# A change to a kernel

A Trainium2 kernel in raw Bass. Each change is traced through the code before it is run; then its result is given, and at the end why.

## The inputs

From the reference program:

~~~python
kernel_name = 'mk_gnn_ffn_d1_gnn_r16_3cc95a'
~~~

The reference program's inputs, by name, type and shape:

~~~text
x: float32 [625, 768]
src: int32 [10000]
dst: int32 [10000]
L0_gnn_W1: float32 [768, 768]
L0_gnn_b1: float32 [768]
L0_gnn_W2: float32 [768, 768]
L0_gnn_b2: float32 [768]
L0_ffn_ln1_g: float32 [768]
L0_ffn_ln1_b: float32 [768]
L0_ffn_ln2_g: float32 [768]
L0_ffn_ln2_b: float32 [768]
L0_ffn_Wq: float32 [12, 768, 64]
L0_ffn_Wk: float32 [12, 768, 64]
L0_ffn_Wv: float32 [12, 768, 64]
L0_ffn_Wp: float32 [768, 768]
L0_ffn_bp: float32 [768]
L0_ffn_Wg: float32 [768, 8]
L0_ffn_W1: float32 [8, 768, 3072]
L0_ffn_b1: float32 [8, 3072]
L0_ffn_W2: float32 [8, 3072, 768]
L0_ffn_b2: float32 [8, 768]
~~~

## The kernel

This version passes the check below. Parts that the changes do not touch are left out, as marked.

~~~python
from contextlib import ExitStack
import concourse.bass as bass
from concourse import mybir
F32 = mybir.dt.float32
F32R = mybir.dt.float32r
BF16 = mybir.dt.bfloat16
F16 = mybir.dt.float16
I32 = mybir.dt.int32
U32 = mybir.dt.uint32
ALU = mybir.AluOpType
ACT = mybir.ActivationFunctionType
AX = mybir.AxisListType.X
N, D = 625, 768
NE = 10000
H, HS = 12, 64
E, DF = 8, 3072
EPS = 1e-5
P = 125
C = N // P
HALF = 314
NP = 2 * HALF
DC = D // 128
HB = D // 2
PAIRS = H // 2
EC = NE // P
EU = 4
GROUPS = [8, 8, EC // EU - 16]
RADIX = 4096
CAP = 128
K_OVER = N // CAP
TILES = E + K_OVER
CH = 3 * D
FCH = DF // (CH // DC)
FW = CH // DC
JW = FW // 128
SCH = 2 * FCH
AHEAD = 3
SLOTS = 4
RAWS = 4
GNN1, GNN2, WQ, WK, WV, WP = range(6)
FRONT = 12
F_SLOTS, F_RAWS = 3, 2
def pairs(hi_lo_a, hi_lo_b):
    (ah, al), (bh, bl) = hi_lo_a, hi_lo_b
    return ((ah, bh), (ah, bl), (al, bh))
def build(nc, x, src, dst, gW1, gb1, gW2, gb2, ln1_g, ln1_b, ln2_g, ln2_b,
          Wq, Wk, Wv, Wp, bp, Wg, W1, b1, W2, b2, out):
    ctx = ExitStack()
    with ctx:
        def sb(name, shape, dt, stack=ctx):
            return stack.enter_context(nc.sbuf_tensor(name, shape, dt))
        def sem(name):
            return ctx.enter_context(nc.semaphore(name))
        def region(name, size, *variants):
            made = {}
            for variant in variants:
                with ExitStack() as s:
                    for n, shape, dt in variant:
                        made[n] = sb(n, shape, dt, s)
            sb(name, [128, size], F32)
            return made
        x1_d = nc.dram_tensor("x1_d", (N, D), F32, kind="Internal").ap()
        xf_d = nc.dram_tensor("xf_d", (N, D), F32, kind="Internal").ap()
        hs_d = nc.dram_tensor("hs_d", ((TILES + 1) * CAP, D), F32, kind="Internal").ap()
        ys_d = nc.dram_tensor("ys_d", ((TILES + 1) * CAP, D), F32, kind="Internal").ap()
        ident = sb("ident", [128, 128], F32)
        identb = sb("identb", [128, 128], BF16)
        cmask = sb("cmask", [P, 126], BF16)
        before = sb("before", [P, P], BF16)
        onesb = sb("onesb", [P, P], BF16)
        onesf = sb("onesf", [P, 1], F32)
        tri8 = sb("tri8", [P, E, E], F32)
        iota8 = sb("iota8", [P, E], F32)
        capk = sb("capk", [P, K_OVER], F32)
        lnT = sb("lnT", [128, 4 * DC], F32)
        rows = sb("rows", [4 * DC, 128], F32)
        b1T = sb("b1T", [128, E * DF // 128], F32)
        wg = sb("wg", [128, DC, E], F32)
        bc = [sb(f"bc{i}", [P, D], F32) for i in range(2)]
        stats = sb("stats", [P, 2, 6], F32)
        mv = sb("mv", [P, 2], F32)
        rstd = sb("rstd", [P, 1], F32)
        var = sb("var", [P, C], F32)
        root = sb("root", [P, C], F32)
        newt = sb("newt", [P, C], F32)
        dinv = sb("dinv", [P, C], F32)
        dtmp = sb("dtmp", [P, 2, C], F32)
# ... lines 88 to 98 left out
        wlo = [sb(f"wlo{i}", [128, CH], F32R) for i in range(F_SLOTS)]
        RB = 7680
        R0 = region("r0", RB + 512,
                    [("S", [P, C, NP], F32), ("ohs", [P, EU, 626], BF16), ("ohd", [P, EU, HALF], BF16),
                     ("zero", [128, D], F32)],
                    [("agh", [128, DC, NP], F32R), ("agl", [128, DC, NP], F32R)],
                    [("hTh", [128, DC, NP], F32R), ("hTl", [128, DC, NP], F32R)],
# ... lines 106 to 131 left out
        S, ohs, ohd = R0["S"], R0["ohs"], R0["ohd"]
# ... lines 133 to 136 left out
        xn = (R1["xnh"], R1["xnl"])
# ... lines 138 to 140 left out
        cint, clo, chi, ei, ef = (R2[n] for n in ("cint", "clo", "chi", "ei", "ef"))
        iota16 = R2["iota16"]
        Sd = (R2["Sh"], R2["Sl"])
        k_ = (R2["kh"], R2["kl"])
        x2, base = R2["x2"], R2["base"]
        xs, tmp, aff, b1r = R3["xs"], R3["tmp"], R3["aff"], R3["b1r"]
# ... lines 147 to 150 left out
        ps = ctx.enter_context(nc.psum_tensor("ps", [128, 8, 512], F32))
        def two(b, rows_=128):
            return ps[0:rows_, b:b + 2, 0:HALF]
        def wide(b, rows_):
            return ps[0:rows_, b:b + 2, 0:HB]
        def halves(t):
            return t.rearrange("p (a b) -> p a b", a=2)
        def blocks(b, rows_, n, width=128):
            flat = ps[0:rows_, b:b + 2, :].rearrange("p a b -> p (a b)")
            return flat[:, 0:n * 128].rearrange("p (n w) -> p n w", w=128)[:, :, 0:width]
        def turned_parts(u):
            c, nb = u % C, min(u % C + 1, 4)
            parts = [(blocks(4 + u % 2, P, nb, P), 0, nb)]
            if c == 4:
                parts.append((ps[0:P, 6:7, 384:384 + P], 4, 1))
            return parts
        def score_banks(u):
            h, c = divmod(u, C)
            return (c + 2 * (h % 2)) % 4
        def score_rows(u):
            b = score_banks(u)
            if u % C < 4:
                return ps[0:P, b, :]
            return ps[0:P, b:b + 2, :].rearrange("p a b -> p (a b)")
        UNITS = H * C
        s_edges, s_x, s_rows, s_b1r, s_wg, s_bc = (sem(n) for n in
                                                   ("edges_in", "x_in", "rows_in", "b1_in", "wg_in", "bias_in"))
# ... lines 178 to 180 left out
        s_const, s_pool = sem("consts_made"), sem("pool_steps")
        s_raw = [sem(f"raw_in{i}") for i in range(RAWS)]
        s_fhi, s_flo0, s_flo = sem("front_hi"), sem("front_lo_first"), sem("front_lo")
        s_var, s_root = sem("variances_made"), sem("roots_made")
        s_vec, s_act = sem("vector_steps"), sem("scalar_steps")
        s_ef, s_oh, s_ohused = sem("edge_columns"), sem("onehots_made"), sem("onehots_used")
        s_cnt, s_cint, s_cdec = sem("counts_done"), sem("counts_read"), sem("counts_decoded")
        s_S, s_deg, s_dinv, s_Shi, s_Slo = (sem(n) for n in ("adj_made", "deg_done", "dinv_made", "adj_hi", "adj_lo"))
        s_ln0, s_xnh, s_xnl, s_xb = (sem(n) for n in ("x_normed", "xn_hi", "xn_lo", "x_plus_b2"))
        s_misc, s_miscev = sem("vectors_turned"), sem("vectors_read")
        s_agg, s_aggh, s_aggl = sem("aggregated"), sem("agg_hi", ), sem("agg_lo")
        s_xw, s_t, s_hh, s_hl = sem("transformed"), sem("hidden_scaled"), sem("hidden_hi"), sem("hidden_lo")
        s_x1, s_xf, s_n1, s_xfb = sem("x1_made"), sem("xf_made"), sem("n1_made"), sem("xf_plus_bp")
        s_n1T, s_aff, s_hTh, s_hTl, s_pad = (sem(n) for n in ("n1_turned", "h_scaled", "hT_hi", "hT_lo", "hT_padded"))
        s_pj, s_pjh, s_pjl = sem("projected"), sem("projected_hi"), sem("projected_lo")
# ... lines 196 to 218 left out
        def wview(t):
            return t[:, :].rearrange("p (c f) -> p c f", c=3)
        class Count:
            def __init__(self, eng, s):
                self.eng, self.s, self.n = eng, s, 0
            def __call__(self, ins):
                self.n += 1
                ins.then_inc(self.s, 1)
                self.eng.wait_ge(self.s, self.n)
        def split(n):
            return (s_flo0, n) if n <= F_SLOTS else (s_flo, n - F_SLOTS)
        USED = {GNN1: (s_xw, C), GNN2: (s_xw, 2 * C), WQ: (s_pj, PAIRS), WK: (s_pj, 2 * PAIRS),
                WV: (s_pj, 2 * PAIRS + C), WP: (s_wp, C)}
        def raw_value(n):
            total = 0
            for m in range(n % F_RAWS, n + 1, F_RAWS):
                total += 48 if m // 2 in (WQ, WK, WV) else 16
            return total
        FULL = [raw_value(FRONT - 2), raw_value(FRONT - 1), 0, 0]
# ... lines 238 to 291 left out
        def _(g):
            step = Count(g, s_pool)
            gp = nc.gpsimd
            gp.iota(iota16[:, :], pattern=[[1, 626]], base=0, channel_multiplier=0,
                    allow_small_or_imprecise_dtypes=True).then_inc(s_const, 1)
            step(gp.memset(ident[:, :], 0.0))
            gp.affine_select(out=ident[:, :], in_=ident[:, :], compare_op=ALU.not_equal, fill=1.0,
                             base=0, pattern=[[-1, 128]], channel_multiplier=1).then_inc(s_const, 1)
            step(gp.memset(identb[:, :], 0.0))
            gp.affine_select(out=identb[:, :], in_=identb[:, :], compare_op=ALU.not_equal, fill=1.0,
                             base=0, pattern=[[-1, 128]], channel_multiplier=1).then_inc(s_const, 1)
            gp.memset(onesf[:, :], 1.0).then_inc(s_const, 1)
            for i, a in enumerate((gb1, gb2)):
                g.dma_start(bc[i][:, :], row(a).broadcast_to((P, D))).then_inc(s_bc, 16)
            gp.memset(onesb[:, :], 1.0).then_inc(s_const, 1)
            step(gp.memset(cmask[:, :], 0.0))
            gp.affine_select(out=cmask[:, :], in_=cmask[:, :], compare_op=ALU.is_ge, fill=-1e30,
                             base=0, pattern=[[-1, 126]], channel_multiplier=1).then_inc(s_const, 1)
            step(gp.memset(before[:, :], 1.0))
            gp.affine_select(out=before[:, :], in_=before[:, :], compare_op=ALU.is_gt, fill=0.0,
                             base=0, pattern=[[1, P]], channel_multiplier=-1).then_inc(s_const, 1)
            step(gp.memset(tri8[:, :, :], 1.0))
            gp.affine_select(out=tri8[:, :, :], in_=tri8[:, :, :], compare_op=ALU.is_ge, fill=0.0,
                             base=0, pattern=[[1, E], [-1, E]], channel_multiplier=0).then_inc(s_const, 1)
            gp.iota(iota8[:, :], pattern=[[1, E]], base=0, channel_multiplier=0,
                    allow_small_or_imprecise_dtypes=True).then_inc(s_const, 1)
            gp.iota(capk[:, :], pattern=[[CAP, K_OVER]], base=CAP, channel_multiplier=0,
                    allow_small_or_imprecise_dtypes=True).then_inc(s_const, 1)
            for n in range(F_SLOTS):
                g.wait_ge(s_fhi, n + 1)
                gp.tensor_tensor(wlo[n][:, :], raw[n % F_RAWS][:, :], whi[n][:, :], ALU.subtract).then_inc(s_flo0, 1)
            g.wait_ge(s_bc, 32)
            g.wait_ge(s_ln0, C)
            for c in range(C):
                gp.tensor_tensor(xs[:, c, :], xs[:, c, :], bc[1][:, :], ALU.add).then_inc(s_xb, 1)
            g.wait_ge(s_xb, C)
            g.dma_start(bc[1][:, :], row(bp).broadcast_to((P, D))).then_inc(s_bp, 16)
            g.wait_ge(s_bp, 16)
            for c in range(C):
                g.wait_ge(s_n1, c + 1)
                gp.tensor_tensor(xf[:, c, :], xf[:, c, :], bc[1][:, :], ALU.add).then_inc(s_xfb, 1)
            g.dma_start(tok(x1_d), xs[:, :, :]).then_inc(s_x1st, 16)
            g.wait_ge(s_xfb, C)
            g.dma_start(tok(xf_d), xf[:, :, :]).then_inc(s_xfst, 16)
# ... lines 336 to 357 left out
            def tile(t):
                g.wait_ge(s_hgT, t + 1)
                g.dma_start(hs[0:CAP, :], hs_d[bass.ds((t + 1) * CAP, CAP), :]).then_inc(s_hs, 16)
                g.wait_ge(s_yev, 2 * t + 2)
                g.dma_start(ys_d[bass.ds(t * CAP, CAP), :], ysb[0:CAP, :]).then_inc(s_yst, 16)
# ... lines 363 to 379 left out
        def _(a):
            act = nc.scalar
            def hi(out_, in_, s, func=ACT.Copy):
                act.activation(out_, in_, func).then_inc(s, 1)
            roots = [0]
            def root_of(n=1):
                roots[0] += 1
                a.wait_ge(s_var, roots[0])
                act.activation(root[:, 0:n], var[:, 0:n], ACT.Sqrt).then_inc(s_root, 1)
            def front(n):
                if n >= F_SLOTS:
                    a.wait_ge(*USED[(n - F_SLOTS) // 2])
                a.wait_ge(s_raw[n % F_RAWS], raw_value(n))
                hi(whi[n % F_SLOTS][:, :], raw[n % F_RAWS][:, :], s_fhi)
# ... lines 394 to 398 left out
            for g in range(len(GROUPS)):
                a.wait_ge(s_ohused, EU * sum(GROUPS[:g + 1]))
                if g:
                    a.wait_ge(s_cdec, g)
                act.activation(cint[:, :, :], ps[0:P, 0:C, 0:HALF], ACT.Copy).then_inc(s_cint, 1)
                if g == 0:
                    for c in range(C):
                        root_of()
                        a.wait_ge(s_ln0, c + 1)
                        hi(xn[0][:, c, :], tmp[:, c % 2, :], s_xnh)
                    for n in range(3):
                        front(n)
            a.wait_ge(s_misc, 1)
            act.activation(lnT[:, :], ps[:, 6, 0:4 * DC], ACT.Copy).then_inc(s_miscev, 1)
            act.activation(b1T[:, :], ps[:, 6, 128:320], ACT.Copy).then_inc(s_miscev, 1)
            root_of(C)
            a.wait_ge(s_dinv, 1)
            for c in range(C):
                act.activation(Sd[0][:, c, :], S[:, c, :], ACT.Copy, scale=dinv[:, c:c + 1]).then_inc(s_Shi, 1)
            def agg(r):
                for m in range(DC):
                    a.wait_ge(s_agg, r * DC + m + 1)
                    if not r and not m:
                        a.wait_ge(s_Slo, C)
                        a.wait_ge(s_zero, 16 * (TILES + 1 + K_OVER))
                    hi(halves(ag[0][:, m, :]), two(2 * (m % 2)), s_aggh)
            agg(0)
            for c in range(C):
                a.wait_ge(s_t, c + 1)
                hi(xn[0][:, c, :], tmp[:, c % 2, :], s_hh, ACT.Relu)
            front(3)
            front(4)
            agg(1)
            for _ in range(2 * C):
                root_of()
            for c in range(C):
# ... lines 435 to 437 left out
                for m in range(DC):
                    act.activation(aff[:, c % 2, m, :], blocks(2 * (c % 2), 128, DC, P)[:, m, :], ACT.Identity,
                                   scale=lnT[:, m:m + 1], bias=lnT[:, DC + m:DC + m + 1]).then_inc(s_aff, 1)
                a.wait_ge(s_aff, DC * (c + 1))
                hi(hT[0][:, :, c * P:(c + 1) * P], aff[:, c % 2, :, :], s_hTh)
# ... lines 443 to 445 left out
            def project_pairs(r):
                for m in range(PAIRS):
                    a.wait_ge(s_pj, r * PAIRS + m + 1)
                    if not r and not m:
                        a.wait_ge(s_xfst, 16)
                    hi(halves((q, k_)[r][0][:, m, :]), two(2 * (m % 2)), s_pjh)
# ... lines 452 to 463 left out
            def split_hi(n, t):
                if isinstance(t, int) and n < SLOTS:
                    a.wait_ge(*USED[WV if n == 0 else WP])
                else:
                    a.wait_ge(s_used, SCH * t + n + 1 - SLOTS)
                a.wait_ge(s_raw[n % RAWS], (SCH // RAWS * 16) * t + FULL[n % RAWS] + 16 * (n // RAWS + 1))
                hi(whi[n % SLOTS][:, :], raw[n % RAWS][:, :], s_mhi)
            def turned(u):
                h, c = divmod(u, C)
                a.wait_ge(s_tr, u + 1)
                if u == 0:
                    a.wait_ge(s_ptz, 1)
                elif c == 0 and h or c == 2 and h:
                    a.wait_ge(s_pv, 2 * h - 1 + c // 2)
                for place, b0, nb in turned_parts(u):
                    ins = act.activation(pT[0][:, b0:b0 + nb, c * P:(c + 1) * P], place, ACT.Copy)
                ins.then_inc(s_trh, 1)
            def head_out(h):
                r0 = 64 * (h % 2)
                a.wait_ge(s_pv, 2 * h + 2)
                hi(halves(q[0][r0:r0 + 64, h // 2, :]), ps[r0:r0 + 64, 6:8, 0:HALF], s_pvh)
# ... lines 485 to 498 left out
            def h2_turned(c):
                a.wait_ge(s_n2T, c + 1)
                for m in range(DC):
                    act.activation(h2T[:, m, c * P:(c + 1) * P], blocks(0, 128, DC, P)[:, m, :], ACT.Identity,
                                   scale=lnT[:, 2 * DC + m:2 * DC + m + 1],
                                   bias=lnT[:, 3 * DC + m:3 * DC + m + 1]).then_inc(s_h2T, 1)
# ... lines 505 to 514 left out
            def tile_in(n_in, n_a):
                a.wait_ge(s_hgT, n_in)
                for m in range(DC):
                    act.activation(hgf[:, m, :], blocks(6, 128, DC, CAP)[:, m, :], ACT.Identity,
                                   scale=lnT[:, 2 * DC + m:2 * DC + m + 1],
                                   bias=lnT[:, 3 * DC + m:3 * DC + m + 1]).then_inc(s_hga, 1)
                a.wait_ge(s_hga, n_a)
                hi(hg[0][:, :, :], hgf[:, :, :], s_hgh)
# ... lines 523 to 557 left out
        def _(d):
            dve = nc.vector
            step = Count(d, s_vec)
            def lo(out_, in_, hi_, s, relu=False):
                if relu:
                    dve.scalar_tensor_tensor(out_, in_, 0.0, hi_, ALU.max, ALU.subtract).then_inc(s, 1)
                else:
                    dve.tensor_tensor(out_, in_, hi_, ALU.subtract).then_inc(s, 1)
            def front(n):
                d.wait_ge(s_fhi, n + 1)
                lo(wlo[n % F_SLOTS][:, :], raw[n % F_RAWS][:, :], whi[n % F_SLOTS][:, :], s_flo)
            def rsqrt(in_, by, op, out_, n):
                rsqrts[0] += 1
                dve.tensor_scalar(var[:, 0:n], in_, by, None, op).then_inc(s_var, 1)
                d.wait_ge(s_root, rsqrts[0])
                step(dve.reciprocal(root[:, 0:n], root[:, 0:n]))
                step(dve.tensor_tensor(newt[:, 0:n], root[:, 0:n], root[:, 0:n], ALU.mult))
                step(dve.tensor_tensor(newt[:, 0:n], newt[:, 0:n], var[:, 0:n], ALU.mult))
                step(dve.tensor_scalar(newt[:, 0:n], newt[:, 0:n], -0.5, 1.5, ALU.mult, ALU.add))
                step(dve.tensor_tensor(out_, newt[:, 0:n], root[:, 0:n], ALU.mult))
            rsqrts = [0]
            def norm(out_, in_):
                dve.bn_stats(stats[:, 0, :], in_[:, 0:HB])
                step(dve.bn_stats(stats[:, 1, :], in_[:, HB:D]))
                step(dve.bn_aggr(mv[:, :], stats[:, :, :]))
                rsqrt(mv[:, 1:2], EPS, ALU.add, rstd[:, :], 1)
                return dve.tensor_scalar(out_, in_, mv[:, 0:1], rstd[:, :], ALU.subtract, ALU.mult)
            dve.memset(R0["zero"][:, :], 0.0).then_inc(s_zt, 1)
# ... lines 586 to 592 left out
            def onehots(i, first):
                for j in range(EU):
                    at = bass.ds(i * EU + j, 1)
                    if not first:
                        d.wait_ge(s_ohused, EU * i + j - (EU - 1))
                    dve.tensor_scalar(ohs[:, j, :], iota16[:, :], ef[:, 0, at], None, ALU.is_equal)
                    dve.tensor_scalar(ohd[:, j, :], iota16[:, 0:HALF], ef[:, 3, at], ef[:, 2, at],
                                      ALU.is_equal, ALU.mult).then_inc(s_oh, 1)
            def decode(g):
                d.wait_ge(s_cint, g + 1)
                dve.tensor_scalar(clo[:, :, :], cint[:, :, :], RADIX - 1, None, ALU.bitwise_and)
                step(dve.tensor_scalar(chi[:, :, :], cint[:, :, :], 12, None, ALU.logical_shift_right))
                dve.tensor_tensor(S[:, :, 0:HALF], S[:, :, 0:HALF], clo[:, :, :], ALU.add)
                dve.tensor_tensor(S[:, :, HALF:NP], S[:, :, HALF:NP], chi[:, :, :], ALU.add).then_inc(s_cdec, 1)
                d.wait_ge(s_cdec, g + 1)
            d.wait_ge(s_const, 10)
            at = 0
            for g, steps in enumerate(GROUPS):
                if g == 0:
                    onehots(0, True)
                    with d.Fori(1, steps) as i:
                        onehots(i, False)
                    d.wait_ge(s_x, 16)
                    for c in range(C):
                        if c >= 2:
                            d.wait_ge(s_xnl, c - 1)
                        norm(tmp[:, c % 2, :], xs[:, c, :]).then_inc(s_ln0, 1)
                        d.wait_ge(s_xnh, c + 1)
                        lo(xn[1][:, c, :], tmp[:, c % 2, :], xn[0][:, c, :], s_xnl)
                else:
                    with d.Fori(at, at + steps) as i:
                        onehots(i, False)
                at += steps
                decode(g)
            for c in range(C):
                last = dve.tensor_tensor(S[:, c, c * P:(c + 1) * P], S[:, c, c * P:(c + 1) * P],
                                         ident[0:P, 0:P], ALU.add).then_inc(s_S, 1)
            d.wait_ge(s_deg, 1)
            dve.tensor_scalar(dtmp[:, 0, :], ps[0:P, 5, 0:C], 0.0, None, ALU.is_gt)
            rsqrt(ps[0:P, 5, 0:C], 1.0, ALU.max, dtmp[:, 1, :], C)
            dve.tensor_tensor(dinv[:, :], dtmp[:, 0, :], dtmp[:, 1, :], ALU.mult).then_inc(s_dinv, 1)
            d.wait_ge(s_dinv, 1)
            for c in range(C):
                d.wait_ge(s_Shi, c + 1)
                dve.scalar_tensor_tensor(Sd[1][:, c, :], S[:, c, :], dinv[:, c:c + 1], Sd[0][:, c, :],
                                         ALU.mult, ALU.subtract).then_inc(s_Slo, 1)
            def agg(r):
                for m in range(DC):
                    d.wait_ge(s_aggh, r * DC + m + 1)
                    lo(halves(ag[1][:, m, :]), two(2 * (m % 2)), halves(ag[0][:, m, :]), s_aggl)
            agg(0)
            d.wait_ge(s_bc, 32)
            for c in range(C):
                d.wait_ge(s_xw, c + 1)
                if c >= 2:
                    d.wait_ge(s_hl, c - 1)
                dve.scalar_tensor_tensor(tmp[:, c % 2, :].rearrange("p (a b) -> p a b", a=2), wide(4 + 2 * (c % 2), P),
                                         dinv[:, c:c + 1], bc[0][:, :].rearrange("p (a b) -> p a b", a=2),
                                         ALU.mult, ALU.add).then_inc(s_t, 1)
                d.wait_ge(s_hh, c + 1)
                lo(xn[1][:, c, :], tmp[:, c % 2, :], xn[0][:, c, :], s_hl, relu=True)
            front(3)
            front(4)
            agg(1)
            d.wait_ge(s_xb, C)
            for c in range(C):
                d.wait_ge(s_xw, C + c + 1)
                dve.scalar_tensor_tensor(xs[:, c, :].rearrange("p (a b) -> p a b", a=2), wide(4 + 2 * (c % 2), P),
                                         dinv[:, c:c + 1], xs[:, c, :].rearrange("p (a b) -> p a b", a=2),
                                         ALU.mult, ALU.add).then_inc(s_x1, 1)
                d.wait_ge(s_x1, c + 1)
                norm(xf[:, c, :], xs[:, c, :]).then_inc(s_xf, 1)
                d.wait_ge(s_xf, c + 1)
                norm(n1[:, c, :], xf[:, c, :]).then_inc(s_n1, 1)
            for c in range(C):
                rows_ = slice(c * P, (c + 1) * P)
# ... lines 669 to 675 left out
            def project_pairs(r):
                for m in range(PAIRS):
                    d.wait_ge(s_pjh, r * PAIRS + m + 1)
                    lo(halves((q, k_)[r][1][:, m, :]), two(2 * (m % 2)), halves((q, k_)[r][0][:, m, :]), s_pjl)
# ... lines 680 to 696 left out
            def turned(u):
                c = u % C
                d.wait_ge(s_trh, u + 1)
                cols = slice(c * P, (c + 1) * P)
                for place, b0, nb in turned_parts(u):
                    ins = dve.tensor_tensor(pT[1][:, b0:b0 + nb, cols], place,
                                            pT[0][:, b0:b0 + nb, cols], ALU.subtract)
                ins.then_inc(s_trl, 1)
            def head_out(h):
                r0 = 64 * (h % 2)
                d.wait_ge(s_pvh, h + 1)
                lo(halves(q[1][r0:r0 + 64, h // 2, :]), ps[r0:r0 + 64, 6:8, 0:HALF],
                   halves(q[0][r0:r0 + 64, h // 2, :]), s_pvl)
# ... lines 710 to 732 left out
            def split_lo(n, t):
                d.wait_ge(s_mhi, SCH * t + n + 1)
                lo(wlo[n % SLOTS][:, :], raw[n % RAWS][:, :], whi[n % SLOTS][:, :], s_mlo)
# ... lines 736 to 814 left out
            def tile_in(n_h):
                d.wait_ge(s_hgh, n_h)
                lo(hg[1][:, :, :], hgf[:, :, :], hg[0][:, :, :], s_hgl)
# ... lines 818 to 863 left out
        def _(pe):
            mm = nc.tensor.matmul
            def wpart(n, c):
                i = (n + c // 3) % F_SLOTS
                return wview(whi[i])[:, c % 3, :], wview(wlo[i])[:, c % 3, :]
            def count(i, first, last):
                for j in range(EU):
                    pe.wait_ge(s_oh, EU * i + j + 1)
                    for m in range(C):
                        ins = mm(ps[0:P, m, 0:HALF], ohs[:, j, m * P:(m + 1) * P], ohd[:, j, :],
                                 start=first and j == 0, stop=last and j == EU - 1)
                    ins.then_inc(s_ohused, 1)
            at = 0
            for g, steps in enumerate(GROUPS):
                if g:
                    pe.wait_ge(s_cint, g)
                count(at, True, False)
                with pe.Fori(at + 1, at + steps - 1) as i:
                    count(i, False, False)
                count(at + steps - 1, False, True)
                at += steps
                if g == 0:
                    pe.wait_ge(s_const, 10)
                    pe.wait_ge(s_rows, 64)
                    pe.wait_ge(s_b1r, 32)
                    nc.tensor.transpose(ps[:, 6, 0:4 * DC], rows[:, :], ident[0:4 * DC, 0:4 * DC])
                    for i in range(2):
                        ins = nc.tensor.transpose(ps[:, 6, 128 + 96 * i:224 + 96 * i], b1r[:, i, :], ident[0:96, 0:96])
                    ins.then_inc(s_misc, 1)
            pe.wait_ge(s_S, C)
            for c2 in range(C):
                for c in range(C):
                    ins = mm(ps[0:P, 5, c2:c2 + 1], S[:, c, c2 * P:(c2 + 1) * P], onesf[:, :],
                             start=c == 0, stop=c == C - 1)
            ins.then_inc(s_deg, 1)
            def aggregate(r):
                for m in range(DC):
                    if r or m >= 2:
                        pe.wait_ge(s_aggl, r * DC + m - 1)
                    for half in range(2):
                        for c in range(C):
                            xp = [t[:, c, m * 128:(m + 1) * 128] for t in xn]
                            sp_ = [t[:, c, half * HALF:(half + 1) * HALF] for t in Sd]
                            for i, (l, rr) in enumerate(pairs(xp, sp_)):
                                ins = mm(ps[:, 2 * (m % 2) + half, 0:HALF], l, rr,
                                         start=c == 0 and i == 0, stop=c == C - 1 and i == 2)
                    ins.then_inc(s_agg, 1)
            def rows_product(lhs, n, c, bank):
                for half in range(2):
                    for m in range(DC):
                        lp = [t[:, m, c * P:(c + 1) * P] for t in lhs]
                        wp = [t[:, half * HB:(half + 1) * HB] for t in wpart(n, m)]
                        for i, (l, rr) in enumerate(pairs(lp, wp)):
                            ins = mm(ps[0:P, bank + half, 0:HB], l, rr,
                                     start=m == 0 and i == 0, stop=m == DC - 1 and i == 2)
                return ins
            pe.wait_ge(s_xnl, C)
            pe.wait_ge(s_Slo, C)
            pe.wait_ge(s_miscev, 2)
            aggregate(0)
            pe.wait_ge(s_aggl, DC)
            pe.wait_ge(*split(2))
            for c in range(C):
                if c >= 2:
                    pe.wait_ge(s_t, c - 1)
                ins = rows_product(ag, 2 * GNN1, c, 4 + 2 * (c % 2))
                ins.then_inc(s_xw, 1)
            pe.wait_ge(s_hl, C)
            aggregate(1)
            pe.wait_ge(s_aggl, 2 * DC)
            pe.wait_ge(*split(4))
            for c in range(C):
                pe.wait_ge(s_x1, c - 1) if c >= 2 else pe.wait_ge(s_t, C)
                rows_product(ag, 2 * GNN2, c, 4 + 2 * (c % 2)).then_inc(s_xw, 1)
            for c in range(C):
                pe.wait_ge(s_n1, c + 1)
# ... lines 940 to 966 left out
            def scores(u):
                h, c = divmod(u, C)
                r0, m = 64 * (h % 2), h // 2
                n = (c + 1) * P + (c + 1) % 2
                if u >= 3:
                    pe.wait_ge(s_ex, u - 2)
                b = score_banks(u)
                for a0, a1 in ((0, min(n, 512)), (512, n)):
                    if a1 <= a0:
                        continue
                    bank = b + a0 // 512
                    qp = [t[r0:r0 + 64, m, c * P:(c + 1) * P] for t in q]
                    kp = [t[r0:r0 + 64, m, a0:a1] for t in k_]
                    d0, d1 = max(c * P, a0), min(n, a1)
                    for i, (l, rr) in enumerate(pairs(qp, kp)):
                        ins = mm(ps[0:P, bank, 0:a1 - a0], l, rr, start=i == 0, stop=i == 2)
                        if i == 0 and d1 > d0:
                            mm(ps[0:P, bank, d0 - a0:d1 - a0], identb[0:P, 0:P], cmask[:, d0 - c * P:d1 - c * P],
                               start=False, stop=False)
                ins.then_inc(s_sc, 1)
            def turn(u):
                pe.wait_ge(s_nm, u + 1)
                if u >= 2:
                    pe.wait_ge(s_trl, u - 1)
                for place, b0, nb in turned_parts(u):
                    for b in range(nb):
                        ins = nc.tensor.transpose(place[:, b, :],
                                                  pr[:, u % 3, (b0 + b) * P:(b0 + b + 1) * P], ident[0:P, 0:P])
                ins.then_inc(s_tr, 1)
            def values(h, half):
                m = h // 2
                pe.wait_ge(s_trl, C * h + (C if half else 3))
                if h:
                    pe.wait_ge(s_pvl, h)
                parts = []
                for b in range(C):
                    t0 = max(b * P - b % 2, half * HALF)
                    t1 = (half + 1) * HALF
                    if t0 < t1:
                        vp = [t[:, b, m * 128:(m + 1) * 128] for t in v]
                        pp = [t[:, b, t0:t1] for t in pT]
                        parts += [(t0, l, rr) for l, rr in pairs(vp, pp)]
                parts = parts[0:2] + parts[3:] + parts[2:3]
                for i, (t0, l, rr) in enumerate(parts):
                    ins = mm(ps[:, 6 + half, t0 - half * HALF:HALF], l, rr, start=i == 0, stop=i == len(parts) - 1)
                ins.then_inc(s_pv, 1)
            def keep_busy(n):
                for _ in range(n):
                    mm(ps[:, 7, 0:512], k_[0][:, 0, 0:128], k_[0][:, 0, 0:512], start=True, stop=True)
            scores(0)
            for i in range(UNITS + 4):
                if i + 1 < UNITS:
                    scores(i + 1)
                    if i < 4:
                        keep_busy(4)
                if i >= 6 and (i - 6) % C == 0:
                    values((i - 6) // C, 0)
                if 2 <= i < UNITS + 2:
# ... lines 1025 to 1029 left out
            def turn_n2(c):
                pe.wait_ge(s_n2, c + 1)
                if c:
                    pe.wait_ge(s_h2T, DC * c)
                for m in range(DC):
                    ins = nc.tensor.transpose(blocks(0, 128, DC, P)[:, m, :], n2[:, c, m * 128:(m + 1) * 128],
                                              ident[0:P, 0:P])
                ins.then_inc(s_n2T, 1)
            def gate_products(c):
                pe.wait_ge(s_h2T, DC * (c + 1))
                for m in range(DC):
                    ins = mm(ps[0:P, 2, c * E:(c + 1) * E], h2T[:, m, c * P:(c + 1) * P], wg[:, m, :],
                             start=m == 0, stop=m == DC - 1)
                return ins
# ... lines 1044 to 1064 left out
            def tile_in(n_in, n_read):
                pe.wait_ge(s_hs, n_in)
                if n_read is not None:
                    pe.wait_ge(s_hgl, n_read)
                for m in range(DC):
                    ins = nc.tensor.transpose(blocks(6, 128, DC, CAP)[:, m, :], hs[0:CAP, m * 128:(m + 1) * 128],
                                              ident[0:CAP, 0:CAP])
                ins.then_inc(s_hgT, 1)
# ... lines 1073 to 1077 left out
                def turn_hid(k):
                    pe.wait_ge(s_hidev, FCH * t + k + 1)
                    if not first or k >= 2:
                        pe.wait_ge(s_bia, FCH * t + k - 1)
                    for j in range(JW):
                        ins = nc.tensor.transpose(blocks(2 + k % 2, 128, JW, CAP)[:, j, :],
                                                  hid[0:CAP, k % 2, j * 128:(j + 1) * 128], ident[0:CAP, 0:CAP])
                    ins.then_inc(s_hidT, 1)
# ... lines 1086 to 1122 left out
_INS = ["x", "src", "dst", "L0_gnn_W1", "L0_gnn_b1", "L0_gnn_W2", "L0_gnn_b2", "L0_ffn_ln1_g", "L0_ffn_ln1_b",
        "L0_ffn_ln2_g", "L0_ffn_ln2_b", "L0_ffn_Wq", "L0_ffn_Wk", "L0_ffn_Wv", "L0_ffn_Wp", "L0_ffn_bp",
        "L0_ffn_Wg", "L0_ffn_W1", "L0_ffn_b1", "L0_ffn_W2", "L0_ffn_b2"]
def kernel(**inputs):
# ... lines 1127 to 1132 left out
    for name in _INS:
        a = _np.ascontiguousarray(inputs[name])
        arrays[f"in_{name}"] = a
        args.append(nc.dram_tensor(f"in_{name}", a.shape, _mybir.dt.from_np(a.dtype), kind="ExternalInput").ap())
    out = nc.dram_tensor("out_x", (N, D), F32, kind="ExternalOutput").ap()
# ... lines 1138 to 1141 left out
~~~

## The check

Each version is built for the chip and then run in the instruction-level simulator with its race detector on. The run must end, and the outputs must be finite and agree with the reference within bounds. A version can fail by a data race, a semaphore race, a deadlock, NaN or inf, wrong values, a read of memory that it has not written, or a refusal by the build. The simulator fills memory that was never written with NaN and refuses most reads of bytes that still belong to an earlier tile.

## Change 1, to the kernel above

~~~diff
--- before.py
+++ after.py
@@ -22,6 +22,8 @@
 DC = D // 128
 HB = D // 2
 PAIRS = H // 2
+BIG = 4096
+DECODE_BUSY, DEG_BUSY = 40, 10
 EC = NE // P
 EU = 4
 GROUPS = [8, 8, EC // EU - 16]
@@ -68,7 +70,6 @@
         cmask = sb("cmask", [P, 126], BF16)
         before = sb("before", [P, P], BF16)
         onesb = sb("onesb", [P, P], BF16)
-        onesf = sb("onesf", [P, 1], F32)
         tri8 = sb("tri8", [P, E, E], F32)
         iota8 = sb("iota8", [P, E], F32)
         capk = sb("capk", [P, K_OVER], F32)
@@ -77,7 +78,12 @@
         b1T = sb("b1T", [128, E * DF // 128], F32)
         wg = sb("wg", [128, DC, E], F32)
         bc = [sb(f"bc{i}", [P, D], F32) for i in range(2)]
-        stats = sb("stats", [P, 2, 6], F32)
+        onesr = sb("onesr", [P, 2], F32R)
+        big = sb("big", [P, 2], BF16)
+        bigi = sb("bigi", [1, 2], I32)
+        stats = sb("stats", [P, C, 2, 6], F32)
+        mvx = sb("mvx", [P, C, 2], F32)
+        rx = sb("rx", [P, 2, C], F32)
         mv = sb("mv", [P, 2], F32)
         rstd = sb("rstd", [P, 1], F32)
         var = sb("var", [P, C], F32)
@@ -99,7 +105,7 @@
         wlo = [sb(f"wlo{i}", [128, CH], F32R) for i in range(F_SLOTS)]
         RB = 7680
         R0 = region("r0", RB + 512,
-                    [("S", [P, C, NP], F32), ("ohs", [P, EU, 626], BF16), ("ohd", [P, EU, HALF], BF16),
+                    [("S", [P, C, NP], I32), ("ohs", [P, EU, 626], BF16), ("ohd", [P, EU, HALF], BF16),
                      ("zero", [128, D], F32)],
                     [("agh", [128, DC, NP], F32R), ("agl", [128, DC, NP], F32R)],
                     [("hTh", [128, DC, NP], F32R), ("hTl", [128, DC, NP], F32R)],
@@ -184,12 +190,13 @@
         s_var, s_root = sem("variances_made"), sem("roots_made")
         s_vec, s_act = sem("vector_steps"), sem("scalar_steps")
         s_ef, s_oh, s_ohused = sem("edge_columns"), sem("onehots_made"), sem("onehots_used")
-        s_cnt, s_cint, s_cdec = sem("counts_done"), sem("counts_read"), sem("counts_decoded")
+        s_cint, s_cdec, s_cadd = sem("counts_read"), sem("counts_decoded"), sem("counts_added")
+        s_busy, s_big, s_bigs, s_bigi = (sem(n) for n in ("ones_made", "big_marked", "big_summed", "big_known"))
         s_S, s_deg, s_dinv, s_Shi, s_Slo = (sem(n) for n in ("adj_made", "deg_done", "dinv_made", "adj_hi", "adj_lo"))
         s_ln0, s_xnh, s_xnl, s_xb = (sem(n) for n in ("x_normed", "xn_hi", "xn_lo", "x_plus_b2"))
         s_misc, s_miscev = sem("vectors_turned"), sem("vectors_read")
         s_agg, s_aggh, s_aggl = sem("aggregated"), sem("agg_hi", ), sem("agg_lo")
-        s_xw, s_t, s_hh, s_hl = sem("transformed"), sem("hidden_scaled"), sem("hidden_hi"), sem("hidden_lo")
+        s_tb, s_xw, s_t, s_hh, s_hl = sem("hidden_biased"), sem("transformed"), sem("hidden_scaled"), sem("hidden_hi"), sem("hidden_lo")
         s_x1, s_xf, s_n1, s_xfb = sem("x1_made"), sem("xf_made"), sem("n1_made"), sem("xf_plus_bp")
         s_n1T, s_aff, s_hTh, s_hTl, s_pad = (sem(n) for n in ("n1_turned", "h_scaled", "hT_hi", "hT_lo", "hT_padded"))
         s_pj, s_pjh, s_pjl = sem("projected"), sem("projected_hi"), sem("projected_lo")
@@ -300,7 +307,6 @@
             step(gp.memset(identb[:, :], 0.0))
             gp.affine_select(out=identb[:, :], in_=identb[:, :], compare_op=ALU.not_equal, fill=1.0,
                              base=0, pattern=[[-1, 128]], channel_multiplier=1).then_inc(s_const, 1)
-            gp.memset(onesf[:, :], 1.0).then_inc(s_const, 1)
             for i, a in enumerate((gb1, gb2)):
                 g.dma_start(bc[i][:, :], row(a).broadcast_to((P, D))).then_inc(s_bc, 16)
             gp.memset(onesb[:, :], 1.0).then_inc(s_const, 1)
@@ -317,7 +323,13 @@
                     allow_small_or_imprecise_dtypes=True).then_inc(s_const, 1)
             gp.iota(capk[:, :], pattern=[[CAP, K_OVER]], base=CAP, channel_multiplier=0,
                     allow_small_or_imprecise_dtypes=True).then_inc(s_const, 1)
+            def add_counts(gr):
+                g.wait_ge(s_cdec, gr + 1)
+                gp.tensor_tensor(S[:, :, 0:HALF], S[:, :, 0:HALF], clo[:, :, :], ALU.add)
+                gp.tensor_tensor(S[:, :, HALF:NP], S[:, :, HALF:NP], chi[:, :, :], ALU.add).then_inc(s_cadd, 1)
             for n in range(F_SLOTS):
+                if n < len(GROUPS) - 1:
+                    add_counts(n)
                 g.wait_ge(s_fhi, n + 1)
                 gp.tensor_tensor(wlo[n][:, :], raw[n % F_RAWS][:, :], whi[n][:, :], ALU.subtract).then_inc(s_flo0, 1)
             g.wait_ge(s_bc, 32)
@@ -402,19 +414,21 @@
                     a.wait_ge(s_cdec, g)
                 act.activation(cint[:, :, :], ps[0:P, 0:C, 0:HALF], ACT.Copy).then_inc(s_cint, 1)
                 if g == 0:
-                    for c in range(C):
-                        root_of()
-                        a.wait_ge(s_ln0, c + 1)
-                        hi(xn[0][:, c, :], tmp[:, c % 2, :], s_xnh)
-                    for n in range(3):
-                        front(n)
-            a.wait_ge(s_misc, 1)
-            act.activation(lnT[:, :], ps[:, 6, 0:4 * DC], ACT.Copy).then_inc(s_miscev, 1)
-            act.activation(b1T[:, :], ps[:, 6, 128:320], ACT.Copy).then_inc(s_miscev, 1)
+                    front(0)
+                    a.wait_ge(s_misc, 1)
+                    act.activation(lnT[:, :], ps[:, 6, 0:4 * DC], ACT.Copy).then_inc(s_miscev, 1)
+                    act.activation(b1T[:, :], ps[:, 6, 128:320], ACT.Copy).then_inc(s_miscev, 1)
+                if g == 1:
+                    front(1)
+            for c in range(C):
+                a.wait_ge(s_S, C)
+                act.activation(Sd[0][:, c, :], S[:, c, :], ACT.Copy).then_inc(s_Shi, 1)
             root_of(C)
-            a.wait_ge(s_dinv, 1)
-            for c in range(C):
-                act.activation(Sd[0][:, c, :], S[:, c, :], ACT.Copy, scale=dinv[:, c:c + 1]).then_inc(s_Shi, 1)
+            root_of(C)
+            for c in range(C):
+                a.wait_ge(s_ln0, c + 1)
+                hi(xn[0][:, c, :], tmp[:, c % 2, :], s_xnh)
+            front(2)
             def agg(r):
                 for m in range(DC):
                     a.wait_ge(s_agg, r * DC + m + 1)
@@ -425,7 +439,7 @@
             agg(0)
             for c in range(C):
                 a.wait_ge(s_t, c + 1)
-                hi(xn[0][:, c, :], tmp[:, c % 2, :], s_hh, ACT.Relu)
+                hi(xn[0][:, c, :], tmp[:, c % 2, :], s_hh)
             front(3)
             front(4)
             agg(1)
@@ -577,9 +591,9 @@
                 step(dve.tensor_tensor(out_, newt[:, 0:n], root[:, 0:n], ALU.mult))
             rsqrts = [0]
             def norm(out_, in_):
-                dve.bn_stats(stats[:, 0, :], in_[:, 0:HB])
-                step(dve.bn_stats(stats[:, 1, :], in_[:, HB:D]))
-                step(dve.bn_aggr(mv[:, :], stats[:, :, :]))
+                dve.bn_stats(stats[:, 0, 0, :], in_[:, 0:HB])
+                step(dve.bn_stats(stats[:, 0, 1, :], in_[:, HB:D]))
+                step(dve.bn_aggr(mv[:, :], stats[:, 0, :, :]))
                 rsqrt(mv[:, 1:2], EPS, ALU.add, rstd[:, :], 1)
                 return dve.tensor_scalar(out_, in_, mv[:, 0:1], rstd[:, :], ALU.subtract, ALU.mult)
             dve.memset(R0["zero"][:, :], 0.0).then_inc(s_zt, 1)
@@ -600,42 +614,60 @@
                                       ALU.is_equal, ALU.mult).then_inc(s_oh, 1)
             def decode(g):
                 d.wait_ge(s_cint, g + 1)
+                if g:
+                    d.wait_ge(s_cadd, g)
                 dve.tensor_scalar(clo[:, :, :], cint[:, :, :], RADIX - 1, None, ALU.bitwise_and)
-                step(dve.tensor_scalar(chi[:, :, :], cint[:, :, :], 12, None, ALU.logical_shift_right))
-                dve.tensor_tensor(S[:, :, 0:HALF], S[:, :, 0:HALF], clo[:, :, :], ALU.add)
-                dve.tensor_tensor(S[:, :, HALF:NP], S[:, :, HALF:NP], chi[:, :, :], ALU.add).then_inc(s_cdec, 1)
-                d.wait_ge(s_cdec, g + 1)
-            d.wait_ge(s_const, 10)
+                dve.tensor_scalar(chi[:, :, :], cint[:, :, :], 12, None, ALU.logical_shift_right).then_inc(s_cdec, 1)
+            d.wait_ge(s_const, 9)
+            dve.tensor_copy(onesr[:, :], onesb[:, 0:2]).then_inc(s_busy, 1)
             at = 0
             for g, steps in enumerate(GROUPS):
                 if g == 0:
                     onehots(0, True)
                     with d.Fori(1, steps) as i:
                         onehots(i, False)
-                    d.wait_ge(s_x, 16)
-                    for c in range(C):
-                        if c >= 2:
-                            d.wait_ge(s_xnl, c - 1)
-                        norm(tmp[:, c % 2, :], xs[:, c, :]).then_inc(s_ln0, 1)
-                        d.wait_ge(s_xnh, c + 1)
-                        lo(xn[1][:, c, :], tmp[:, c % 2, :], xn[0][:, c, :], s_xnl)
                 else:
                     with d.Fori(at, at + steps) as i:
                         onehots(i, False)
                 at += steps
                 decode(g)
-            for c in range(C):
-                last = dve.tensor_tensor(S[:, c, c * P:(c + 1) * P], S[:, c, c * P:(c + 1) * P],
-                                         ident[0:P, 0:P], ALU.add).then_inc(s_S, 1)
+            d.wait_ge(s_cdec, len(GROUPS))
+            dve.tensor_tensor(S[:, :, 0:HALF], S[:, :, 0:HALF], clo[:, :, :], ALU.add)
+            step(dve.tensor_tensor(S[:, :, HALF:NP], S[:, :, HALF:NP], chi[:, :, :], ALU.add))
+            for c in range(C):
+                dve.tensor_tensor(S[:, c, c * P:(c + 1) * P], S[:, c, c * P:(c + 1) * P],
+                                  ident[0:P, 0:P], ALU.add).then_inc(s_S, 1)
+            for c in range(C):
+                d.wait_ge(s_Shi, c + 1)
+                lo(Sd[1][:, c, :], S[:, c, :], Sd[0][:, c, :], s_Slo)
+            d.wait_ge(s_x, 16)
+            for c in range(C):
+                for i in range(2):
+                    ins = dve.bn_stats(stats[:, c, i, :], xs[:, c, i * HB:(i + 1) * HB])
+            step(ins)
+            for c in range(C):
+                ins = dve.bn_aggr(mvx[:, c, :], stats[:, c, :, :])
+            step(ins)
+            rsqrt(mvx[:, :, 1], EPS, ALU.add, rx[:, 0, :], C)
             d.wait_ge(s_deg, 1)
-            dve.tensor_scalar(dtmp[:, 0, :], ps[0:P, 5, 0:C], 0.0, None, ALU.is_gt)
-            rsqrt(ps[0:P, 5, 0:C], 1.0, ALU.max, dtmp[:, 1, :], C)
-            dve.tensor_tensor(dinv[:, :], dtmp[:, 0, :], dtmp[:, 1, :], ALU.mult).then_inc(s_dinv, 1)
+            deg = ps[0:P, 5, 0:2 * C].rearrange("p (c o) -> p c o", o=2)[:, :, 0]
+            dve.tensor_scalar(dtmp[:, 0, :], deg, 0.0, None, ALU.is_gt)
+            rsqrt(deg, 1.0, ALU.max, dtmp[:, 1, :], C)
+            step(dve.tensor_tensor(dinv[:, :], dtmp[:, 0, :], dtmp[:, 1, :], ALU.mult))
+            dve.tensor_tensor(rx[:, 1, :], rx[:, 0, :], dinv[:, :], ALU.mult).then_inc(s_dinv, 1)
+            step(dve.reduce_max(mv[:, 0:1], deg, AX))
+            dve.tensor_scalar(big[:, 0:1], mv[:, 0:1], float(BIG), None, ALU.is_ge).then_inc(s_big, 1)
             d.wait_ge(s_dinv, 1)
-            for c in range(C):
-                d.wait_ge(s_Shi, c + 1)
-                dve.scalar_tensor_tensor(Sd[1][:, c, :], S[:, c, :], dinv[:, c:c + 1], Sd[0][:, c, :],
-                                         ALU.mult, ALU.subtract).then_inc(s_Slo, 1)
+            for c in range(C + 1):
+                if c < C:
+                    dve.tensor_scalar(tmp[:, c % 2, :], xs[:, c, :], mvx[:, c, 0:1], rx[:, 1, c:c + 1],
+                                      ALU.subtract, ALU.mult).then_inc(s_ln0, 1)
+                if c:
+                    d.wait_ge(s_xnh, c)
+                    lo(xn[1][:, c - 1, :], tmp[:, (c - 1) % 2, :], xn[0][:, c - 1, :], s_xnl)
+                if c == 1:
+                    d.wait_ge(s_bigs, 1)
+                    dve.tensor_copy(bigi[0:1, 0:1], ps[0:1, 4, 0:1]).then_inc(s_bigi, 1)
             def agg(r):
                 for m in range(DC):
                     d.wait_ge(s_aggh, r * DC + m + 1)
@@ -648,9 +680,12 @@
                     d.wait_ge(s_hl, c - 1)
                 dve.scalar_tensor_tensor(tmp[:, c % 2, :].rearrange("p (a b) -> p a b", a=2), wide(4 + 2 * (c % 2), P),
                                          dinv[:, c:c + 1], bc[0][:, :].rearrange("p (a b) -> p a b", a=2),
-                                         ALU.mult, ALU.add).then_inc(s_t, 1)
+                                         ALU.mult, ALU.add).then_inc(s_tb, 1)
+                d.wait_ge(s_tb, c + 1)
+                dve.tensor_scalar(tmp[:, c % 2, :], tmp[:, c % 2, :], 0.0, dinv[:, c:c + 1], ALU.max, ALU.mult
+                                  ).then_inc(s_t, 1)
                 d.wait_ge(s_hh, c + 1)
-                lo(xn[1][:, c, :], tmp[:, c % 2, :], xn[0][:, c, :], s_hl, relu=True)
+                lo(xn[1][:, c, :], tmp[:, c % 2, :], xn[0][:, c, :], s_hl)
             front(3)
             front(4)
             agg(1)
@@ -883,31 +918,52 @@
                 count(at + steps - 1, False, True)
                 at += steps
                 if g == 0:
-                    pe.wait_ge(s_const, 10)
+                    pe.wait_ge(s_const, 9)
                     pe.wait_ge(s_rows, 64)
                     pe.wait_ge(s_b1r, 32)
                     nc.tensor.transpose(ps[:, 6, 0:4 * DC], rows[:, :], ident[0:4 * DC, 0:4 * DC])
                     for i in range(2):
                         ins = nc.tensor.transpose(ps[:, 6, 128 + 96 * i:224 + 96 * i], b1r[:, i, :], ident[0:96, 0:96])
                     ins.then_inc(s_misc, 1)
-            pe.wait_ge(s_S, C)
+            def keep_busy(n, left, right):
+                for _ in range(n):
+                    mm(ps[0:left.shape[-1], 7, 0:512], left, right, start=True, stop=True)
+            keep_busy(DECODE_BUSY, onesb[:, :], ohs[:, 0, 0:512])
+            pe.wait_ge(s_busy, 1)
+            pe.wait_ge(s_Shi, C)
+            pe.wait_ge(s_Slo, C)
             for c2 in range(C):
                 for c in range(C):
-                    ins = mm(ps[0:P, 5, c2:c2 + 1], S[:, c, c2 * P:(c2 + 1) * P], onesf[:, :],
-                             start=c == 0, stop=c == C - 1)
+                    for i, t in enumerate(Sd):
+                        ins = mm(ps[0:P, 5, 2 * c2:2 * c2 + 2], t[:, c, c2 * P:(c2 + 1) * P], onesr[:, :],
+                                 start=c == 0 and i == 0, stop=c == C - 1 and i == 1)
             ins.then_inc(s_deg, 1)
-            def aggregate(r):
+            keep_busy(DEG_BUSY, onesb[:, :], ohs[:, 0, 0:512])
+            pe.wait_ge(s_big, 1)
+            mm(ps[0:1, 4, 0:2], big[:, 0:1], onesb[:, 0:2], start=True, stop=True).then_inc(s_bigs, 1)
+            keep_busy(DEG_BUSY, onesb[:, :], ohs[:, 0, 0:512])
+            pe.wait_ge(s_bigi, 1)
+            any_big = pe.value_load(bigi[0:1, 0:1], min_val=0, max_val=P)
+            def aggregate(r, exact):
                 for m in range(DC):
                     if r or m >= 2:
                         pe.wait_ge(s_aggl, r * DC + m - 1)
                     for half in range(2):
                         for c in range(C):
+                            if not r and not m and not half:
+                                pe.wait_ge(s_xnl, c + 1)
                             xp = [t[:, c, m * 128:(m + 1) * 128] for t in xn]
                             sp_ = [t[:, c, half * HALF:(half + 1) * HALF] for t in Sd]
-                            for i, (l, rr) in enumerate(pairs(xp, sp_)):
-                                ins = mm(ps[:, 2 * (m % 2) + half, 0:HALF], l, rr,
-                                         start=c == 0 and i == 0, stop=c == C - 1 and i == 2)
+                            products = pairs(sp_, xp)[0:2 if exact else 3]
+                            for i, (rr, l) in enumerate(products):
+                                ins = mm(ps[:, 2 * (m % 2) + half, 0:HALF], l, rr, start=c == 0 and i == 0,
+                                         stop=c == C - 1 and i == len(products) - 1)
                     ins.then_inc(s_agg, 1)
+            def aggregation(r):
+                with pe.If(any_big > 0):
+                    aggregate(r, False)
+                with pe.If(any_big < 1):
+                    aggregate(r, True)
             def rows_product(lhs, n, c, bank):
                 for half in range(2):
                     for m in range(DC):
@@ -917,10 +973,8 @@
                             ins = mm(ps[0:P, bank + half, 0:HB], l, rr,
                                      start=m == 0 and i == 0, stop=m == DC - 1 and i == 2)
                 return ins
-            pe.wait_ge(s_xnl, C)
-            pe.wait_ge(s_Slo, C)
             pe.wait_ge(s_miscev, 2)
-            aggregate(0)
+            aggregation(0)
             pe.wait_ge(s_aggl, DC)
             pe.wait_ge(*split(2))
             for c in range(C):
@@ -929,7 +983,7 @@
                 ins = rows_product(ag, 2 * GNN1, c, 4 + 2 * (c % 2))
                 ins.then_inc(s_xw, 1)
             pe.wait_ge(s_hl, C)
-            aggregate(1)
+            aggregation(1)
             pe.wait_ge(s_aggl, 2 * DC)
             pe.wait_ge(*split(4))
             for c in range(C):
@@ -1010,15 +1064,12 @@
                 for i, (t0, l, rr) in enumerate(parts):
                     ins = mm(ps[:, 6 + half, t0 - half * HALF:HALF], l, rr, start=i == 0, stop=i == len(parts) - 1)
                 ins.then_inc(s_pv, 1)
-            def keep_busy(n):
-                for _ in range(n):
-                    mm(ps[:, 7, 0:512], k_[0][:, 0, 0:128], k_[0][:, 0, 0:512], start=True, stop=True)
             scores(0)
             for i in range(UNITS + 4):
                 if i + 1 < UNITS:
                     scores(i + 1)
                     if i < 4:
-                        keep_busy(4)
+                        keep_busy(4, k_[0][:, 0, 0:128], k_[0][:, 0, 0:512])
                 if i >= 6 and (i - 6) % C == 0:
                     values((i - 6) // C, 0)
                 if 2 <= i < UNITS + 2:
~~~

### Trace

1. Hunks in order.
- BIG, DECODE_BUSY and DEG_BUSY are added. onesf goes; onesr, big, bigi, mvx and rx come; stats grows to [P, C, 2, 6].
- S becomes I32. New semaphores are s_cadd, s_busy, s_big, s_bigs, s_bigi and s_tb; s_cnt goes.
- GpSimd loses one s_const increment and gains `add_counts` for groups 0 and 1.
- ScalarE reorders front(0..2), the lnT/b1T reads, the S high part, the roots and the xn high parts; Relu moves to VectorE.
- VectorE: the decode, the adjacency sum, a batched norm of x, degrees, the big flag, the tmp loop and a two-step hidden.
- TensorE: filler products in bank 7, degrees from Sd in bank 5, a flag in bank 4, a register load, two `pe.If` branches.

2. s_const. The remaining increments are iota16, ident, identb, onesb, cmask, before, tri8, iota8 and capk: 9. Both printed waits became 9. Waits in left-out lines cannot be checked.

3. Decode handshake, three groups. decode(0) waits s_cint 1, writes clo and chi, s_cdec=1. GpSimd waits 1, adds into S, s_cadd=1. decode(1) waits s_cint 2 and `d.wait_ge(s_cadd, g)` with 1 before rewriting clo. add_counts(1) waits s_cdec 2, which implies s_cadd 1, so its read of S follows the completed first addition even between Pool instructions. decode(2) waits s_cadd 2. VectorE then waits s_cdec 3 and adds the last counts itself. Only chi carries the increment; VectorE is strict FIFO, and chi follows clo. On GpSimd each core does its share of both adds in turn, so the second's completion covers both. S, clo and chi are closed, and cint reuse is held by `a.wait_ge(s_cdec, g)`.

4. Arithmetic on I32. The Trainium skill's VectorE page states fp32 internals, exact below 2^24; counts come from 10000 edges and stay far below. Adding the F32 identity yields integers. The `step` after the second add orders both adds before the diagonal writes.

5. Could the queues lock? After cint 1, ScalarE does front(0) and waits s_misc, which TensorE raises after group 0 once rows and b1r have arrived. Group 1 on TensorE needs s_cint 1, already raised. GpSimd does add_counts(0) before its wait on s_fhi 1, then add_counts(1), needing decode(1), which needs cint 2; ScalarE issues that after front(0) and the bank 6 reads. front(2) comes after the five xn copies, and GpSimd's wait for s_fhi 3 comes after both add_counts calls, so no adjacency step depends on it. TensorE needs split(2) = s_flo0 2, from fronts 0 and 1. The DMA that refills raw is left out; its old consumers keep their order.

6. Sd. ScalarE waits s_S 5, copies S to Sd[0], s_Shi to 5. VectorE's low part waits s_Shi c+1, which follows s_S 5, so its read of S is ordered. Sd may alias clo or iota16 in region r2 (layout left out); every reader of those ended before s_S 5, by s_cadd 2 and VectorE order.

7. Roots. VectorE calls rsqrt twice with n = 5 (variances, degrees); ScalarE calls root_of(C) twice, in that order. Later 2C calls match two norms per c. var and root are rewritten only after the stepped products that read them. dtmp[:, 0, :] is read after several later steps.

8. Degrees. onesr is written by VectorE, s_busy 1, and TensorE waits it. Moving size is 2; output columns 2*c2..2*c2+1 in bank 5. Each start clears the bank's bits, but the groups are sequential and earlier data stays. VectorE's deg takes columns 0, 2, .., 8 after s_deg. Fillers then write bank 7 while VectorE reads bank 5: another bank. rows_product rewrites bank 5 only after TensorE waited s_big, which follows the stepped reduce_max of deg.

9. Fillers before that. onesb [125, 125] against ohs[:, 0, 0:512]: output 125 rows, one full bank 7. ohs was seen through s_oh and is last written before the final counts. Would agh overwrite ohs under a filler? ScalarE's first agh write waits s_agg, raised by a later matmul of the in-order TensorE. Until `pe.wait_ge(s_miscev, 2)` bank 6 is read by ScalarE only and, after the transposes, is not rewritten.

10. Flag. big[:, 0:1] is written after mv is stepped; s_big, matmul to ps[0:1, 4, 0:2], s_bigs, copy to bigi[0:1, 0:1], s_bigi, then value_load. Bank 4's last counts were read by cint 3, which precedes s_S. bigi element 1 is unwritten and unread. VectorE meets `d.wait_ge(s_bigs, 1)` in trip c = 1, and TensorE's chain to it needs only s_big, raised earlier: no cycle.

11. Branches. any_big > 0 and any_big < 1 exclude each other for integers; each raises s_agg six times. `pairs(sp_, xp)` gives (Sh,xh), (Sh,xl), (Sl,xh); the exact branch drops the Sl term, and `len(products) - 1` moves stop. Every entry of S is at most its column sum, below 4096, so Sl is zero provided F32R holds 12-bit integers; the Trainium skill does not give that width. For r = 0 the inner s_xnl waits rise 1..5 in the first half, before any later use.

12. tmp loop; the old `d.wait_ge(s_xnl, c - 1)` is gone. Trip 0 writes tmp[0]; trip 1 writes tmp[1], waits s_xnh 1, lo reads tmp[0]; trip 2 writes tmp[0]. ScalarE's read is closed by s_xnh 1. VectorE's own read in lo stands before its write: a write after a read on one strict-FIFO queue. The skill's VectorE page warns of the same-engine read after write, where fresh data is not yet visible; here the earlier operation only takes old data, and its inputs are consumed before the next one streams results. Trip 4 rewrites tmp[0] after s_xnh 3 likewise; trip 5 only reads. A detector that demands a semaphore even here would object, a residual risk.

13. Hidden. s_tb c+1 orders the in-place max and multiply by dinv; s_t follows, ScalarE copies, VectorE subtracts. dinv is non-negative, so relu then scale is right, and it supplies the source factor for aggregation 2. In layer 1 the factor is in rx[:, 1, :] = rstd·dinv. The target factor remains in the dinv multiply after rows_product. GpSimd changes xs only after s_ln0 5, when every norm read has finished.

14. Forecast. No certain fault follows. The riskiest new access is the tmp rewrite of step 12, closed across engines by `d.wait_ge(s_xnh, c)` and on VectorE by queue order; next is GpSimd's sum into S, closed by `d.wait_ge(s_cadd, g)`. The version is expected to pass.

Verdict before the run: it passes the check (chance of passing: 77 in 100).

### Result

The version failed with a data race.

~~~text
RaceCondition: Single-core race (core 0)
WRITE(tmp) without proper synchronization with prior op READ(tmp) which is DVE instruction #221, but this WRITE is only synchronized with DVE instructions through #219.
Prior Instruction I-2171 : DVE TensorTensor wait:S[xn_hi]>=1 out=[dt.float32r@xnl_set:[[3840, 125], [1, 768]]] in=[dt.float32@tmp_set:[[1536, 125], [1, 768]], dt.float32r@xnh_set:[[3840, 125], [1, 768]]] op=AluOpType.subtract  update:S[xn_lo]++1
Current Instruction I-2174 : DVE TensorScalarPtr out=[dt.float32@tmp_set:[[1536, 125], [1, 768]]] in=[dt.float32@xs_set+1536:[[3840, 125], [1, 768]], dt.float32@mvx_set+4:[[10, 125], [1, 1]], dt.float32@rx_set+7:[[10, 125], [1, 1]]] op0=AluOpType.subtract reverse0=False op1=AluOpType.mult reverse1=False apply_transpose=False is_tensor_scalar_addr=False is_scalar_tensor_tensor=False is_tensor_tensor_scan=False negate_second_output=False  update:S[x_normed]++1
~~~

## Trying a fix

Step 12 already named this as its residual risk: I-2171 is the `lo` of trip 1, I-2174 the rewrite of `tmp[:, 0, :]` in trip 2, ordered only through #219 against the reader #221. The repair restores the dropped `s_xnl` wait of `c - 1`.

~~~diff
--- before.py
+++ after.py
@@ -661,4 +661,6 @@
             for c in range(C + 1):
                 if c < C:
+                    if c >= 2:
+                        d.wait_ge(s_xnl, c - 1)
                     dve.tensor_scalar(tmp[:, c % 2, :], xs[:, c, :], mvx[:, c, 0:1], rx[:, 1, c:c + 1],
                                       ALU.subtract, ALU.mult).then_inc(s_ln0, 1)
~~~

Before trips 2, 3 and 4 write `tmp`, `s_xnl` must reach 1, 2 and 3, which the subtractions of the preceding trips supply, so the last reader of each half has completed and no wait can lock. The hidden loop already waits on `s_hl`. No memory or new count is added. What remains is a fault later in the run, in the register branches or the left-out refill of `raw`. Chance of passing: 86 in 100.

The patched version passed the check.

The pass confirms the cause and the cure for this check; the patched version was not run on a chip. The wait on `s_xnl` orders each rewrite after the reader of its slot. A wait on `s_xnl` for `c` right after `lo` would also do, but would make the `bigi` copy wait too.

## Why change 1 failed

The deciding rule comes from the message: to this check, issue order alone does not order a VectorE operation's write after an earlier VectorE operation's read. In the passing kernel the removed `if c >= 2: d.wait_ge(s_xnl, c - 1)` protected the two slots. The `step` waits inside `norm`, on operations issued after the earlier `lo`, stood before the rewrite as well; the batched norm took them out of this loop too.

Harm on a chip is not run and not settled. The Trainium skill's VectorE page measures stale reads after writes.

The trace in hindsight. Step 12 went wrong. It found the removed wait and the exact pair in trip 2, then closed it with "a write after a read on one strict-FIFO queue" and "its inputs are consumed before the next one streams results". Strict FIFO is issue order, and the check takes neither claim in place of a wait. The step itself ended by naming a detector that demands a semaphore here as a residual risk.

The printed code showed the needed care: the old loop waited on `s_xnl`, the hidden loop still has `d.wait_ge(s_hl, c - 1)` before its rewrite of `tmp`, and `Count` waits after every step. Step 14 repeated the closure as "queue order", so its "No certain fault follows" was false.

Step 3 also names queue order for `clo`: "VectorE is strict FIFO, and chi follows clo". The case differs: there GpSimd waits on `s_cdec`, which the later `chi` operation increments, while the rewrite of `tmp` had no wait on its reader or on anything behind it. To the check a wait on a later VectorE operation covers the earlier ones, and the patched version keeps those lines and passes. That settles nothing about the chip.

To carry over. When a VectorE loop over alternating slots is rewritten, check that each rewrite of a slot comes after an explicit drain or a wait that covers its last reader, for example on that reader's own increment or on one of a later VectorE operation, even when that reader is on VectorE too: this check does not accept VectorE's queue order for a write after a read.
